# A change to a kernel

A Trainium2 kernel in raw Bass. Each change is traced through the code before it is run; then its result is given, and at the end why.

## The inputs

The reference program's inputs, by name, type and shape:

~~~text
L0_attn_hidden_states: float32 [8, 256, 128]
L0_attn_Wq: float32 [128, 128]
L0_attn_bq: float32 [128]
L0_attn_Wk: float32 [128, 128]
L0_attn_bk: float32 [128]
L0_attn_Wv: float32 [128, 128]
L0_attn_bv: float32 [128]
L0_attn_Wo: float32 [128, 128]
L0_attn_bo: float32 [128]
L0_attn_rel_k: float32 [41, 8]
L0_attn_rel_v: float32 [41, 8]
L0_ffn_gamma1: float32 [128]
L0_ffn_Wq: float32 [128, 128]
L0_ffn_bq: float32 [128]
L0_ffn_Wdown: float32 [128, 64]
L0_ffn_bdown: float32 [64]
L0_ffn_Wup: float32 [64, 256]
L0_ffn_bup: float32 [256]
L0_ffn_Wo: float32 [128, 128]
L0_ffn_bo: float32 [128]
L0_ffn_gamma2: float32 [128]
L0_ffn_Wg: float32 [128, 8]
L0_ffn_bg: float32 [8]
L0_ffn_We: float32 [8, 128, 128]
L1_attn_gamma: float32 [128]
L1_attn_w_q: float32 [128, 128]
L1_attn_w_kv: float32 [128, 256]
L1_attn_w_out: float32 [128, 128]
L1_ffn_gate_w: float32 [8, 128]
L1_ffn_gate_b: float32 [8]
L1_ffn_w1: float32 [8, 128, 176]
L1_ffn_b1: float32 [8, 176]
L1_ffn_w3: float32 [8, 128, 176]
L1_ffn_b3: float32 [8, 176]
L1_ffn_w2: float32 [8, 176, 128]
L1_ffn_b2: float32 [8, 128]
L1_ffn_sw1: float32 [128, 176]
L1_ffn_sb1: float32 [176]
L1_ffn_sw3: float32 [128, 176]
L1_ffn_sb3: float32 [176]
L1_ffn_sw2: float32 [176, 128]
L1_ffn_sb2: float32 [128]
~~~

## The kernel

This version passes the check below. Parts that the changes do not touch are left out, as marked.

~~~python
from contextlib import ExitStack
import concourse.bass as bass
from concourse import mybir
F32 = mybir.dt.float32
ALU = mybir.AluOpType
ACT = mybir.ActivationFunctionType
AX_X = mybir.AxisListType.X
P = 128
B = 8
S = 256
C = S // P
E = 128
H0, D0 = 16, 8
REL = 20
NREL = 2 * REL + 1
QI = P // H0
RT = S // QI
RTC = RT // C
PAIRS = RT // 2
L = 64
NE = 8
H1, D1 = 8, 16
HID = 176
REM = HID - P
NX = NE + 1
NR = NE // 2
SPARE = P - 2 * REM
NSH = -(-REM // SPARE)
NCH = NX + NR
LN_EPS = 1e-5
RMS_EPS = 1e-6
NORM_GUARD = 1e-24 / E
DEN_GUARD = 1e-5
TOP_K = 2
MT = 32
PER = P // MT
KB = 64
NKB = S // KB
NEAR = 32
WIN = KB + 2 * NEAR
TV0, TV1 = S - P - (REL // QI + 1) * QI, S + NEAR
TV = TV1 - TV0
CORNER = REL // QI + 1
TVC = (CORNER + 1) * QI
NP = NE // 2
START, PAIR0 = 0, 1
RESIDUAL = PAIR0 + 8
STEPS_PER_PAIR = 3
DVE_MOVES = 8
LAG_TURN, LAG_REL = 2, 4
WEIGH = PAIR0 + STEPS_PER_PAIR * (PAIRS + LAG_REL)
WEIGH_AT = (PAIR0 + STEPS_PER_PAIR * (PAIRS + 1), WEIGH)
BACK_AT = (WEIGH + 1, WEIGH + 3)
DIVIDE = WEIGH + 4
TURN_OUT, PROJECT_OUT = DIVIDE + 1, DIVIDE + 2
STEPS = PROJECT_OUT + 1
def counted(name, n):
    return [(name, k) for k in range(n)]
def once(*names):
    return [(name, 0) for name in names]
PREPARE = ["norm0", "scale0", "turn0", "project0", "split0", "blocks0"]
EARLY = (once("norm1", "root1", "scale1", "turn1", "down", "up")
# ... lines 63 to 68 left out
LATE = once("route", "rank") + counted("chunk", NCH + 2) + once("turn_rw") + counted("join", 1 + NP) + once("store")
PREPARE_STEPS = [50, 51, 52, 52, 55, 62]
LATE_STEPS = [2, 4, 4, 9, 12, 18, 20, 24, 33, 36, 39, 44, 48, 50, 51, 52, 52, 52, 56, 59, 61, 65, 66, 67]
EARLY_STEPS = [0, 0, 3, 5, 7, 10, 10, 10, 10, 13, 16, 19, 23, 25, 29, 31, 31, 32, 34, 38, 38, 41, 41, 44, 46,
               47, 47, 49, 50, 50, 50, 51, 52, 54, 54, 55, 58, 60, 61, 61, 61, 61, 61, 61, 61, 62, 62, 63,
               63, 63, 63, 64, 65, 65, 65, 66, 67]
PIECE_STEP = {**dict(zip(LATE, LATE_STEPS)), **dict(zip(EARLY, EARLY_STEPS))}
PREPARE_AT = [[x for x, at in zip(PREPARE, PREPARE_STEPS) if at == step] for step in range(STEPS)]
PIECES_AT = [[x for x in LATE + EARLY if PIECE_STEP[x] == step] for step in range(STEPS)]
assert PIECE_STEP[("join", 0)] <= PIECE_STEP[("out3", 0)]
LATE_SPAN = 41
W_COLS = [("ident", P), ("head_mask", H0), ("query_mask", QI), ("head_mask3", H1), ("earlier", NE * NE), ("half", P),
# ... lines 81 to 86 left out
R_COLS = [("bq_dh", E), ("bv", E), ("rv_first", D0), ("rv_last", D0), ("bo", E), ("fbq", E), ("fbkv", 2 * E), ("fbo", E),
          ("fbg", NE), ("gate_b", NE)]
def offsets(cols):
    out, at = {}, 0
    for name, n in cols:
        out[name] = (at, n)
        at += n
    return out, at
W_AT, W_N = offsets(W_COLS)
R_AT, R_N = offsets(R_COLS)
def build(nc, x_in, wpack, rpack, b2, relkT, relv, out):
    ctx = ExitStack()
    with ctx:
        def sb(name, *shape):
            return ctx.enter_context(nc.sbuf_tensor(name, list(shape), F32))
        def sem(name, per):
            return ctx.enter_context(nc.semaphore(name)), per
        def view(t, off, dims, p0=0, np_=P):
            a = t[:]
            row = a.ap[0][0]
            return bass.AP(a.tensor, p0 * row + off, [[row, np_]] + [list(d) for d in dims])
        def raised(signal, t, k):
            s, per = signal
            if isinstance(t, int):
                return s, max(t * per + k, 0)
            return s, t * per + max(k, 0)
        w = sb("w", P, W_N)
        r = sb("r", P, R_N)
        def wc(name, a=0, b=None, p0=0, p1=P):
            at, n = W_AT[name]
            return w[p0:p1, at + a:at + (n if b is None else b)]
        def rc(name):
            at, n = R_AT[name]
            return r[:, at:at + n]
        def rbc(name, copies):
            at, n = R_AT[name]
            return view(r, at, [[0, copies], [1, n]])
        ident = wc("ident")
        HH = H0 * H0
        b2s = sb("b2s", NX, E)
        expo = sb("expo", P, 8)
        half_root = sb("half_root", P, 1)
        TKN = 2 * S
# ... lines 130 to 141 left out
        qdh = sb("qdh", P, C, E)
        vraw = sb("vraw", P, C, E)
        V9 = H0 * (D0 + 1)
        v9 = sb("v9", P, 2 * C * V9 + MT)
        qbd = sb("qbd", P, RT // 2, P)
        qr = sb("qr", P, RT, P)
        nmx = sb("nmx", P, RT)
        pm = sb("pm", P, 3, 2, S)
        pT = sb("pT", P, RT, C, P)
        turn_mask = sb("turn_mask", P, QI)
        rvm = sb("rvm", P, 512)
        w2 = sb("w2", P, RT, D0)
        relo = sb("relo", P, C, E)
        oT = sb("oT", P, C, 512)
        rden = sb("rden", P, C, H0)
        on = sb("on", P, C, E)
        onT = sb("onT", P, S)
        x1 = sb("x1", P, C, E)
        st_b, mv_b, ve_b, rs_b = sb("st_b", P, C, 6), sb("mv_b", P, C, 2), sb("ve_b", P, 2, C), sb("rs_b", P, 2, C)
        xl = sb("xl", P, C, E)
        hh = sb("hh", P, C, E)
# ... lines 163 to 168 left out
        kv1 = sb("kv1", P, C, 2 * E)
        prod = sb("prod", P, C, H0 * H0 * D0)
        lg = sb("lg", P, C, H0 * H0)
        lmx = sb("lmx", P, C, H0)
        lsum = sb("lsum", P, C, H0)
        at1 = sb("at1", P, C, E)
        atT = sb("atT", P, S)
        o3, o3T = at1, atT
        y = sb("y", P, C, E)
        ysq = sb("ysq", P, E)
        ss = sb("ss", P, C)
        gl = sb("gl", P, C, NE)
        gmx, gsum = sb("gmx", P, C), sb("gsum", P, C)
        x2 = sb("x2", P, C, E)
        q3 = sb("q3", P, S)
        q3h = sb("q3h", P, H1, S)
        k3 = sb("k3", P, S)
        V17 = H1 * (D1 + 1)
        v17 = sb("v17", P, C * V17 + MT)
# ... lines 188 to 202 left out
        EK, EV = 2 * S + QI, S + NEAR + P
# ... lines 204 to 206 left out
        bank = [ctx.enter_context(nc.psum_tensor(f"bank{j}", [P, 512], F32)) for j in range(8)]
        b_t = bank[2:4]
        b_rv, b_o = bank[4], bank[5]
        b_s = [bank[0], b_o]
        b_p = bank[0]
        m0, m1 = bank[6], bank[7]
        d_qdh = nc.dram_tensor("d_qdh", [S, D0, H0], F32, kind="Internal").ap()
        d_w2 = nc.dram_tensor("d_w2", [RT, QI, H0, D0], F32, kind="Internal").ap()
        d_ev = nc.dram_tensor("d_ev", [EV, D0], F32, kind="Internal").ap()
        w_in0, w_in1, r_in, small_in = (sem(n, 16) for n in ("w_in0", "w_in1", "r_in", "small_in"))
        rel_in, tk_in, ev_out, tv_in = (sem(n, 16) for n in ("rel_in", "tk_in", "ev_out", "tv_in"))
        tables_ready = sem("tables_ready", 1)
        ones_set, rel_filled, w_folded = (sem(n, 1) for n in ("ones_set", "rel_filled", "w_folded"))
        x_loaded, xres_ready, ln_a, rstd_a, xn_ready = sem("x_loaded", 16), sem("xres_ready", 1), sem("ln_a", 5), sem("rstd_a", 1), sem("xn_ready", 1)
        xnT_ps, xnT_ready, qk_ps, v_ps = sem("xnT_ps", 1), sem("xnT_ready", 1), sem("qk_ps", 1), sem("v_ps", 1)
        qT_ready, kT_ready, qdh_ready, v_ready = sem("qT_ready", 1), sem("kT_ready", NKB), sem("qdh_ready", 1), sem("v_ready", 1)
        vraw_ready, v_off_ready = sem("vraw_ready", 1), sem("v_off_ready", 1)
        qdh_out, qr_in, qbd_ready = sem("qdh_out", 16), sem("qr_in", 16 * QI), sem("qbd_ready", 4)
        s_ps, max_ready, exp_ready = sem("s_ps", PAIRS), sem("max_ready", PAIRS), sem("exp_ready", PAIRS)
        pT_ps, pT_dve, pT_act = sem("pT_ps", PAIRS), sem("pT_dve", PAIRS // DVE_MOVES), sem("pT_act", PAIRS - PAIRS // DVE_MOVES)
        rv_ps, rv_masked, rv_sum = sem("rv_ps", 4), sem("rv_masked", 4), sem("rv_sum", 4)
        w2_out, relo_in = sem("w2_out", 16 * QI), sem("relo_in", 16)
        o_ps, oT_ready, back_ps = sem("o_ps", C), sem("oT_ready", C), sem("back_ps", C)
        o_steps, on_ready = sem("o_steps", 1), sem("on_ready", 1)
        onT_ps, onT_ready, wo_ps, x1_ready = sem("onT_ps", 1), sem("onT_ready", 1), sem("wo_ps", 1), sem("x1_ready", 1)
        ln_b, rstd_b, h_ready, hT_ps, hT_ready = sem("ln_b", 5), sem("rstd_b", 1), sem("h_ready", 1), sem("hT_ps", 1), sem("hT_ready", 1)
        qd_ps, dT_ready, q1_ready, kv_ps, kv_ready = sem("qd_ps", 1), sem("dT_ready", 1), sem("q1_ready", 1), sem("kv_ps", 1), sem("kv_ready", 1)
        xl_ready, res_b = sem("xl_ready", 1), sem("res_b", 1)
        qk_prod, qk_prod1, qk_sum, l_max, l_sub, l_exp = sem("qk_prod", 2), sem("qk_prod1", 1), sem("qk_sum", 4), sem("l_max", 1), sem("l_sub", 1), sem("l_exp", 1)
        l_sum, l_rec, pv_prod, pv_prod1, pv_sum, at_ready = sem("l_sum", 1), sem("l_rec", 1), sem("pv_prod", 2), sem("pv_prod1", 1), sem("pv_sum", 4), sem("at_ready", 1)
        atT_ps, atT_ready, fo_ps, y_ready = sem("atT_ps", 1), sem("atT_ready", 1), sem("fo_ps", 1), sem("y_ready", 1)
        y_sq, ss_eps, rstd_y, h2_ready = sem("y_sq", 2), sem("ss_eps", 1), sem("rstd_y", 1), sem("h2_ready", 1)
        h2T_ps, h2T_ready, g_ps = sem("h2T_ps", 1), sem("h2T_ready", 1), sem("g_ps", 1)
        g_steps, g_exp, gate_ready = sem("g_steps", 3), sem("g_exp", 1), sem("gate_ready", 3)
# ... lines 241 to 255 left out
        def late_bank(t, n):
            return bank[0] if late_banks(t) == 2 and n % 2 == 0 else bank[1]
        def late_banks(t):
            return 2 if isinstance(t, int) and t >= B - 2 else 1
        def turns(eng, prepare, attention, rest):
            def body(ta, tb, tc, more=True):
                for step in range(STEPS):
                    attention(ta, step)
                    if more:
                        for name in PREPARE_AT[step]:
                            prepare(ta + 1, name)
                    for name, n in PIECES_AT[step]:
                        t = tc if (name, n) in LATE else tb
                        if t is not None:
                            rest(t, name, n)
            for name in PREPARE:
# ... lines 272 to 275 left out
            with eng.Fori(3, B - 1) as t:
                body(t, t - 1, t - 2)
            body(B - 1, B - 2, B - 3, more=False)
            for n, piece in enumerate(EARLY):
                rest(B - 1, *piece)
# ... lines 281 to 285 left out
        def _(sp):
            n0 = W_AT["fWq"][0]
            sp.dma_start(xin[:], x_in[0].rearrange("(c p) e -> p c e", p=P)).then_inc(x_loaded[0], 16)
            sp.dma_start(w[:, 0:n0], wpack[:, 0:n0]).then_inc(w_in0[0], 16)
            sp.wait_ge(rel_filled[0], 1)
            for qi in range(QI):
                sp.dma_start(tk[qi * D0:(qi + 1) * D0, :], ek[0:D0, QI - 1 - qi:QI - 1 - qi + TKN]).then_inc(tk_in[0], 16)
            sp.wait_ge(rel_filled[0], 2)
            sp.dma_start(d_ev.rearrange("m d -> (m d)").rearrange("(a n) -> a n", a=1)[:, TV0 * D0:], ev[0:1, TV0 * D0:]).then_inc(ev_out[0], 16)
            sp.wait_ge(ev_out[0], 16)
            sp.dma_start(tv[:], bass.AP(d_ev.tensor, TV0 * D0, [[D0, P], [1, TV * D0]])).then_inc(tv_in[0], 16)
            def due(signal, t, k):
                value = t * signal[1] + k
                return signal[0], value if isinstance(value, int) else sp.snap(value)
            def met(mark):
                if not isinstance(mark[1], int) or mark[1] > 0:
                    sp.wait_ge(*mark)
            def rows(t, queries, scored, written):
                met(queries)
                met(scored)
                sp.dma_start(d_qdh.rearrange("(c p) d h -> p c (d h)", p=P), qdh[:]).then_inc(qdh_out[0], 16)
                met(written)
                for qi in range(QI):
                    dst = view(qr, qi * H0, [[P, RT], [1, H0]], qi * D0, D0)
                    src = d_qdh.rearrange("(r q) d h -> q d r h", q=QI)[qi]
                    sp.dma_start(dst, src).then_inc(qr_in[0], 16)
            def body(t, more=True):
                rel_sums, rel_written, on_before = due(rv_sum, t, 4), due(w2_out, t, 16 * QI), due(on_ready, t, 0)
                if more:
                    xn_before, xres_before = due(xn_ready, t, 1), due(xres_ready, t, 1)
                    marks = due(qdh_ready, t, 2), due(s_ps, t, PAIRS), due(qdh_out, t, 32)
                    at = (t + 1) * (S * E) if isinstance(t, int) else sp.snap((t + 1) * (S * E))
                    met(xn_before)
                    met(xres_before)
                    sp.dma_start(xin[:], bass.AP(x_in.tensor, at, [[E, P], [P * E, C], [1, E]])).then_inc(x_loaded[0], 16)
                    rows(t, *marks)
                met(rel_sums)
                met(on_before)
                for q in range(QI):
                    src = bass.AP(w2[:].tensor, q * RT * D0, [[QI * RT * D0, H0], [D0, RT], [1, D0]])
                    sp.dma_start(d_w2.rearrange("r q h d -> q h r d")[q], src).then_inc(w2_out[0], 16)
                met(rel_written)
                sp.dma_start(relo[:], d_w2.rearrange("(c r) q h d -> (r q) c (h d)", c=C)).then_inc(relo_in[0], 16)
            rows(0, due(qdh_ready, 0, 1), due(s_ps, 0, 0), due(qdh_out, 0, 16))
            sp.dma_start(w[:, n0:], wpack[:, n0:]).then_inc(w_in1[0], 16)
            body(0)
            body(1)
            body(2)
            with sp.Fori(3, B - 1) as t:
                body(t)
            body(B - 1, more=False)
            sp.wait_ge(stored[0], 16 * B)
        @block.scalar
        def _(act):
            copy, idn, exp = ACT.Copy, ACT.Identity, ACT.Exp
            act.dma_start(r[:], rpack.partition_broadcast(P)).then_inc(r_in[0], 16)
            act.dma_start(ek[0:D0, S - REL + QI - 1:S + REL + QI], relkT).then_inc(rel_in[0], 16)
            act.dma_start(ev[0:1, (S - 1 - REL) * D0:(S + REL) * D0], relv).then_inc(rel_in[0], 16)
            act.dma_start(b2s[:], b2).then_inc(small_in[0], 16)
            def evict(t, ps, k, done, src, dst, free=None):
                act.wait_ge(*raised(ps, t, k))
                if free:
                    act.wait_ge(*raised(*free))
                act.activation(dst, src, copy).then_inc(done[0], 1)
            def prepare(t, name):
                if name == "turn0":
# ... lines 352 to 363 left out
            def attention(t, step):
                if step == START:
                    act.wait_ge(*raised(vraw_ready, t, 1))
                    act.wait_ge(*raised(o_ps, t, 0))
                    act.activation(view(v9, 0, [[V9, C], [D0 + 1, H0], [1, D0]]), view(vraw, 0, [[E, C], [D0, H0], [1, D0]]),
                                   copy).then_inc(v_ready[0], 1)
                elif PAIR0 <= step < WEIGH:
                    p, part = divmod(step - PAIR0, STEPS_PER_PAIR)
                    if part == 0 and p < PAIRS:
                        weights(t, p)
                    elif part == 2 and 0 <= p - LAG_TURN < PAIRS and (p - LAG_TURN) % DVE_MOVES:
                        move_pT(t, p - LAG_TURN)
                if step in WEIGH_AT:
                    c = WEIGH_AT.index(step)
                    evict(t, o_ps, c + 1, oT_ready, b_o[:], oT[:, c], (back_ps, t, c + 1 - C))
                elif step == TURN_OUT:
                    evict(t, onT_ps, 1, onT_ready, b_o[:, 0:S], onT[:], (wo_ps, t, 0))
            def weights(t, p):
                act.wait_ge(*raised(max_ready, t, p + 1))
                act.wait_ge(*raised(pT_ps, t, p - 2))
                for j in range(2):
                    a = act.activation(pm[:, p % 3, j], b_s[p % 2][:, j * S:(j + 1) * S], exp,
                                       bias=nmx[:, 2 * p + j:2 * p + j + 1])
                a.then_inc(exp_ready[0], 1)
            def move_pT(t, p):
                act.wait_ge(*raised(pT_ps, t, p + 1))
                if p <= DVE_MOVES:
                    act.wait_ge(*raised(o_ps, t, 0))
                src = view(b_t[p % 2], 0, [[P, 2 * C], [1, H0], [H0, QI]])
                dst = view(pT, 2 * p * C * P, [[P, 2 * C], [QI, H0], [1, QI]])
                act.activation(dst, src, copy).then_inc(pT_act[0], 1)
            def rest(t, name, n):
                if name == "turn1":
                    if isinstance(t, int):
# ... lines 398 to 403 left out
                elif name == "soft":
                    act.wait_ge(*raised(l_sub, t, 1))
                    act.activation(lg[:], lg[:], exp, scale=float(D0) ** -0.5).then_inc(l_exp[0], 1)
                elif name == "turn_mix":
                    evict(t, atT_ps, 1, atT_ready, m0[:, 0:S], atT[:], (fo_ps, t, 0))
                elif name == "out1":
                    act.wait_ge(*raised(y_ready, t, 1))
                    for c in range(C):
                        act.wait_ge(*raised(y_sq, t, c))
                        act.activation(ysq[:], y[:, c], ACT.Square, accum_out=ss[:, c:c + 1]).then_inc(y_sq[0], 1)
                elif name == "turn2":
                    evict(t, h2T_ps, 1, h2T_ready, m0[:, 0:S], h2T[:], (we_ps, t, 0))
                elif name == "gate":
                    act.wait_ge(*raised(g_steps, t, 3))
                    act.activation(gl[:], gl[:], exp).then_inc(g_exp[0], 1)
                elif name == "turn3":
                    evict(t, h3T_ps, 1, h3T_ready, m0[:, 0:S], h3T[:], (v3_ps, t, 0))
                elif name == "qkv3":
                    act.wait_ge(*raised(qk3_ps, t, 1))
                    act.wait_ge(*raised(s3_ps, t, 0))
                    act.wait_ge(*raised(q3h_ready, t, 0))
                    act.activation(q3[:], m1[:, 0:S], copy)
                    act.activation(k3[:], m1[:, S:2 * S], copy).then_inc(qk3_ready[0], 1)
                elif name == "sum3":
                    act.wait_ge(*raised(vsum_ps, t, 1))
                    act.wait_ge(*raised(o3_den, t, 0))
                    act.activation(vsum[:], m1[:, 0:V17], copy).then_inc(vsum_ready[0], 1)
                elif name == "taylor":
                    act.wait_ge(*raised(o3_ps, t, 0))
                    act.wait_ge(*raised(s3_ps, t, n + 1))
                    act.activation(sq[:, n], (m0, m1)[n % 2][:], ACT.Square, scale=0.5 ** 0.5,
                                   bias=half_root[:]).then_inc(sq_ready[0], 1)
                elif name == "keep3":
# ... lines 437 to 459 left out
        def _(pool):
# ... lines 461 to 469 left out
            def prepare(t, name):
                if name == "norm0":
                    pool.wait_ge(*raised(ln_a, t, 5))
                    pool.wait_ge(*raised(xn_ready, t, 0))
                    g.tensor_tensor(rs_a[:], ve_a[:], expo[:, 0:C], ALU.pow).then_inc(rstd_a[0], 1)
                elif name == "blocks0":
                    if isinstance(t, int):
                        pool.wait_ge(w_in0[0], 16)
                    pool.wait_ge(*raised(qT_ready, t, 1))
                    block_queries(t, 0)
                    block_queries(t, 1)
# ... lines 481 to 495 left out
            def block_queries(t, k):
                pool.wait_ge(*raised(s_ps, t, 4 * (k - 1)))
                n = RT // 4
                g.tensor_tensor(view(qbd, k % 2 * n * P, [[P, n], [H0, QI], [1, H0]]),
                                view(qT, k * n * QI, [[QI, n], [1, QI], [0, H0]]),
                                view(w, W_AT["head_mask"][0], [[0, n], [0, QI], [1, H0]]),
                                ALU.mult).then_inc(qbd_ready[0], 1)
            def rest(t, name, n):
                if name == "root1":
                    pool.wait_ge(*raised(ln_b, t, 5))
                    pool.wait_ge(*raised(h_ready, t, 0))
                    g.tensor_tensor(rs_b[:], ve_b[:], view(expo, 0, [[0, 2], [1, C]]), ALU.pow).then_inc(rstd_b[0], 1)
                elif name == "scale1":
                    pool.wait_ge(*raised(xl_ready, t, 1))
                    pool.wait_ge(*raised(y_ready, t, 0))
                    g.tensor_tensor(xl[:], xl[:], rbc("fbo", C), ALU.add).then_inc(res_b[0], 1)
                elif name == "dot" and n != 3:
                    c, heads = n // 2, H0 if n == 0 else H0 // 2
                    pool.wait_ge(*raised(kv_ready, t, 1))
                    pool.wait_ge(*raised(o3_ps, t, 0))
                    g.tensor_tensor(view(prod, c * HH * D0, [[H0 * D0, heads], [D0, H0], [1, D0]]),
                                    view(q1, c * E, [[D0, heads], [0, H0], [1, D0]]),
                                    view(kv1, c * 2 * E, [[0, heads], [D0, H0], [1, D0]]), ALU.mult).then_inc(qk_prod[0], 1)
                elif name == "mix" and n != 3:
                    c, heads = n // 2, H0 if n == 0 else H0 // 2
                    pool.wait_ge(*raised(l_exp, t, 1))
                    g.tensor_tensor(view(prod, c * HH * D0, [[H0 * D0, heads], [H0, D0], [1, H0]]),
                                    view(lg, c * HH, [[H0, heads], [0, D0], [1, H0]]),
                                    view(kv1, c * 2 * E + E, [[0, heads], [H0, D0], [1, H0]]), ALU.mult).then_inc(pv_prod[0], 1)
                elif name == "root2":
                    pool.wait_ge(*raised(ss_eps, t, 1))
                    pool.wait_ge(*raised(h2_ready, t, 0))
                    g.tensor_tensor(rs_b[:, 0], ve_b[:, 0], expo[:, 0:C], ALU.pow).then_inc(rstd_y[0], 1)
                elif name == "turn2":
                    pool.wait_ge(*raised(y_ready, t, 1))
                    pool.wait_ge(*raised(x3_ready, t, 0))
                    g.tensor_tensor(x2[:], x1[:], y[:], ALU.add).then_inc(x1_sum[0], 1)
                elif name == "norm3":
                    pool.wait_ge(*raised(var_c, t, 2))
                    g.tensor_tensor(rs_b[:, 0], ve_b[:, 0], expo[:, 0:C], ALU.pow).then_inc(rstd_c[0], 1)
                elif name == "qkv3":
                    pool.wait_ge(*raised(qk3_ready, t, 1))
                    pool.wait_ge(*raised(s3_ps, t, 0))
                    for h in range(0, H1, 2):
                        g.tensor_tensor(q3h[:, h:h + 2], view(q3, 0, [[0, 2], [1, S]]),
                                        view(w, W_AT["head_mask3"][0] + h, [[1, 2], [0, S]]), ALU.mult).then_inc(q3h_ready[0], 1)
                elif name == "norm4":
                    pool.wait_ge(*raised(ln_d, t, 5))
                    g.tensor_tensor(rs_b[:, 0], ve_b[:, 0], expo[:, 0:C], ALU.pow).then_inc(rstd_d[0], 1)
                elif name == "store":
                    pool.wait_ge(*raised(eo_acc, t, C * NX))
                    pool.dma_start(out[t].rearrange("(c p) e -> p c e", p=P), xo[:]).then_inc(stored[0], 16)
# ... lines 548 to 550 left out
        def _(dve):
            v = nc.vector
            scale0 = float(D0) ** -0.5
            def fill_ends():
                dve.wait_ge(rel_in[0], 32)
                lo, hi = S - REL + QI - 1, S + REL + QI
                v.tensor_copy(view(hu, 0, [[1, lo]], 0, D0), view(hu, lo, [[0, lo]], 0, D0))
                v.tensor_copy(view(hu, hi, [[1, EK - hi]], 0, D0), view(hu, hi - 1, [[0, EK - hi]], 0, D0)).then_inc(rel_filled[0], 1)
                lo, hi = S - 1 - REL, S + REL
                v.tensor_copy(view(prod, TV0 * D0, [[D0, lo - TV0], [1, D0]], 0, 1), view(prod, lo * D0, [[0, lo - TV0], [1, D0]], 0, 1))
                v.tensor_copy(view(prod, hi * D0, [[D0, EV - hi], [1, D0]], 0, 1),
                              view(prod, (hi - 1) * D0, [[0, EV - hi], [1, D0]], 0, 1)).then_inc(rel_filled[0], 1)
            def fold_scales():
                dve.wait_ge(w_in0[0], 16)
                dve.wait_ge(r_in[0], 16)
                for n in ("WqT", "WqT_dh", "bq"):
                    v.tensor_scalar(wc(n), wc(n), scale0, None, ALU.mult)
                v.tensor_tensor(bkf[:], wc("bk"), wc("rk_first"), ALU.add)
                v.tensor_tensor(bkl[:], wc("bk"), wc("rk_last"), ALU.add)
                v.tensor_scalar(rc("bq_dh"), rc("bq_dh"), scale0, None, ALU.mult).then_inc(w_folded[0], 1)
                dve.wait_ge(w_folded[0], 1)
                dve.wait_ge(ones_set[0], 1)
            def rel_tables():
                dve.wait_ge(tk_in[0], 16 * QI)
                dve.wait_ge(tv_in[0], 16)
                at, n = S - KB + QI - NEAR, KB // QI
                k = QI * D0
                v.tensor_scalar(view(tkw, 0, [[WIN, n], [1, NEAR]], 0, k), view(tk, at, [[QI, n], [1, NEAR]], 0, k),
                                tk[:, 0:1], None, ALU.subtract)
                v.tensor_scalar(view(tkw, NEAR, [[WIN, n], [1, WIN - NEAR]], 0, k), view(tk, at + NEAR, [[QI, n], [1, WIN - NEAR]], 0, k),
                                tk[:, TKN - 1:TKN], None, ALU.subtract)
                for dst, x, end in ((tv_right, S, "rv_last"), (tv_left, TV0, "rv_first")):
                    a = v.tensor_tensor(view(dst, 0, [[D0, TVC], [1, D0]]), view(tv, (x - TV0) * D0, [[D0, TVC], [1, D0]]),
                                        view(r, R_AT[end][0], [[0, TVC], [1, D0]]), ALU.subtract)
                for q in range(QI):
                    a = v.tensor_reduce(turn_mask[:, QI - 1 - q:QI - q], view(w, W_AT["ident"][0] + q, [[QI, H0]]), AX_X, ALU.add)
                a.then_inc(tables_ready[0], 1)
            def fold_gains():
                dve.wait_ge(w_in1[0], 16)
                for n, gain in (("fWq", "gamma1"), ("fWdown", "gamma1"), ("fWg", "gamma2"), ("fWe", "gamma2"),
                                ("aWq", "gamma3"), ("aWk", "gamma3"), ("aWv", "gamma3")):
                    v.tensor_scalar(wc(n), wc(n), wc(gain), None, ALU.mult)
                v.tensor_scalar(wc("b1"), wc("b1"), 0.5, None, ALU.mult).then_inc(w_folded[0], 1)
                dve.wait_ge(w_folded[0], 2)
            def moments(t, src, st, mv, ve, steps):
                for c in range(C):
                    a = v.bn_stats(st[:, c], src[:, c])
                a.then_inc(steps[0], 1)
                dve.wait_ge(*raised(steps, t, 1))
# ... lines 600 to 607 left out
                return v.tensor_scalar(ve, mv[:, :, 1], 1 / E, LN_EPS, ALU.mult, ALU.add)
            def normed(dst, src, mv, rs):
                for c in range(C):
                    a = v.tensor_scalar(dst[:, c], src[:, c], mv[:, c, 0:1], rs[:, c:c + 1], ALU.subtract, ALU.mult)
                return a
            def prepare(t, name):
                if name == "norm0":
                    dve.wait_ge(*raised(x_loaded, t, 16))
                    moments(t, xin, st_a, mv_a, ve_a[:], ln_a).then_inc(ln_a[0], 1)
                    if isinstance(t, int) and t == 0:
                        fill_ends()
                elif name == "scale0":
                    dve.wait_ge(*raised(rstd_a, t, 1))
                    dve.wait_ge(*raised(xnT_ps, t, 0))
                    normed(xn, xin, mv_a, rs_a).then_inc(xn_ready[0], 1)
                    if isinstance(t, int) and t == 0:
                        fold_scales()
                elif name == "split0":
# ... lines 626 to 631 left out
            def attention(t, step):
                if step == START:
                    if isinstance(t, int) and t == 0:
                        rel_tables()
                elif PAIR0 <= step < WEIGH:
                    p, part = divmod(step - PAIR0, STEPS_PER_PAIR)
                    if part == 0 and p < PAIRS:
                        dve.wait_ge(*raised(s_ps, t, p + 1))
                        dve.wait_ge(*raised(exp_ready, t, 0))
                        v.tensor_reduce(nmx[:, 2 * p:2 * p + 2], b_s[p % 2][:].rearrange("p (j k) -> p j k", j=2),
                                        AX_X, ALU.max, negate=True).then_inc(max_ready[0], 1)
                    elif part == 1 and p >= LAG_REL and (p - LAG_REL) % 4 == 3:
                        rel_values(t, (p - LAG_REL) // 4)
                    elif part == 2 and 0 <= p - LAG_TURN < PAIRS and (p - LAG_TURN) % DVE_MOVES == 0:
                        move_pT(t, p - LAG_TURN)
                elif step == DIVIDE:
                    dve.wait_ge(*raised(back_ps, t, C))
                    o4 = [view(b_t[c], 0, [[MT, H0], [1, D0]]) for c in range(C)]
                    dve.wait_ge(*raised(on_ready, t, 0))
                    for c in range(C):
                        v.reciprocal(rden[:, c], view(b_t[c], D0, [[MT, H0]]))
                    dve.wait_ge(*raised(relo_in, t, 16))
                    for c in range(C):
                        a = v.tensor_tensor(view(on, c * E, [[D0, H0], [1, D0]]), o4[c], view(relo, c * E, [[D0, H0], [1, D0]]), ALU.add)
# ... lines 656 to 658 left out
                    v.tensor_tensor(view(on, 0, [[E, C], [D0, H0], [1, D0]]), view(on, 0, [[E, C], [D0, H0], [1, D0]]),
                                    view(rden, 0, [[H0, C], [1, H0], [0, D0]]), ALU.mult).then_inc(on_ready[0], 1)
                elif step == PROJECT_OUT:
                    dve.wait_ge(*raised(wo_ps, t, 1))
                    dve.wait_ge(*raised(xres_ready, t, 1))
                    dve.wait_ge(*raised(x1_sum, t, 0))
                    v.tensor_tensor(x1[:], b_rv[:, 0:C * E].rearrange("p (c e) -> p c e", c=C), xres[:], ALU.add).then_inc(x1_ready[0], 1)
            def move_pT(t, q):
                dve.wait_ge(*raised(pT_ps, t, q + 1))
                if q == 0:
                    dve.wait_ge(*raised(o_ps, t, 0))
                    dve.wait_ge(*raised(rv_ps, t, 0))
                v.tensor_copy(view(pT, 2 * q * C * P, [[P, 2 * C], [QI, H0], [1, QI]]),
                              view(b_t[q % 2], 0, [[P, 2 * C], [1, H0], [H0, QI]])).then_inc(pT_dve[0], 1)
            def rel_values(t, k):
                dve.wait_ge(*raised(rv_ps, t, k + 1))
                dve.wait_ge(*raised(rv_sum, t, k))
                v.tensor_tensor(rvm[:].rearrange("p (r q d) -> p r q d", r=8, q=QI),
                                b_rv[:].rearrange("p (r q d) -> p r q d", r=8, q=QI),
                                view(turn_mask, 0, [[0, 8], [1, QI], [0, D0]]), ALU.mult).then_inc(rv_masked[0], 1)
                dve.wait_ge(*raised(rv_masked, t, k + 1))
                if k == 0:
                    dve.wait_ge(*raised(w2_out, t, 0))
                v.tensor_reduce(w2[:, 8 * k:8 * k + 8, :], view(rvm, 0, [[QI * D0, 8], [1, D0], [D0, QI]]), AX_X, ALU.add).then_inc(rv_sum[0], 1)
            def rest(t, name, n):
                if name == "norm1":
                    if isinstance(t, int) and t == 0:
                        fold_gains()
                    dve.wait_ge(*raised(x1_ready, t, 1))
                    moments(t, x1, st_b, mv_b, ve_b[:, 0], ln_b)
                    v.tensor_scalar(ve_b[:, 1], mv_b[:, :, 1], (1.0 + RMS_EPS) / E, LN_EPS * RMS_EPS, ALU.mult, ALU.add).then_inc(ln_b[0], 1)
                elif name == "scale1":
                    dve.wait_ge(*raised(rstd_b, t, 1))
# ... lines 692 to 699 left out
                elif name == "up":
                    dve.wait_ge(*raised(kv_ps, t, 1))
                    dve.wait_ge(*raised(pv_prod, t, 0))
                    v.tensor_tensor(kv1[:], m1[:].rearrange("p (c e) -> p c e", c=C), rbc("fbkv", C), ALU.add).then_inc(kv_ready[0], 1)
                elif name == "dot" and n == 3:
                    c, at = n // 2, n % 2 * HH // 2
                    dve.wait_ge(*raised(kv_ready, t, 1))
# ... lines 707 to 710 left out
                elif name == "dot_sum":
                    c, at = n // 2, n % 2 * HH // 2
                    if n == 3:
                        dve.wait_ge(*raised(qk_prod1, t, 1))
                    else:
                        dve.wait_ge(*raised(qk_prod, t, 2 - c))
                    v.tensor_reduce(lg[:, c, at:at + HH // 2], view(prod, (c * HH + at) * D0, [[D0, HH // 2], [1, D0]]),
                                    AX_X, ALU.add).then_inc(qk_sum[0], 1)
                elif name == "soft":
                    dve.wait_ge(*raised(qk_sum, t, 2 * C))
                    v.tensor_reduce(lmx[:], view(lg, 0, [[H0, C * H0], [1, H0]]), AX_X, ALU.max).then_inc(l_max[0], 1)
                    dve.wait_ge(*raised(l_max, t, 1))
                    v.tensor_tensor(view(lg, 0, [[H0, C * H0], [1, H0]]), view(lg, 0, [[H0, C * H0], [1, H0]]),
                                    view(lmx, 0, [[1, C * H0], [0, H0]]), ALU.subtract).then_inc(l_sub[0], 1)
                elif name == "soft_sum":
                    dve.wait_ge(*raised(l_exp, t, 1))
                    v.tensor_reduce(lsum[:], view(lg, 0, [[H0, C * H0], [1, H0]]), AX_X, ALU.add).then_inc(l_sum[0], 1)
                    dve.wait_ge(*raised(l_sum, t, 1))
                    v.reciprocal(lsum[:], lsum[:]).then_inc(l_rec[0], 1)
# ... lines 730 to 735 left out
                elif name == "mix_sum":
# ... lines 737 to 741 left out
                    v.tensor_reduce(at1[:, c, n % 2 * E // 2:(n % 2 + 1) * E // 2], view(prod, (c * HH + at) * D0, [[H0, E // 2], [1, H0]]),
                                    AX_X, ALU.add).then_inc(pv_sum[0], 1)
                elif name == "mix_scale":
                    dve.wait_ge(*raised(pv_sum, t, 2 * C))
# ... lines 746 to 753 left out
                elif name == "root2":
                    dve.wait_ge(*raised(y_sq, t, 2))
                    v.tensor_scalar(ve_b[:, 0], ss[:], 1.0 / E, RMS_EPS, ALU.mult, ALU.add).then_inc(ss_eps[0], 1)
                elif name == "scale2":
                    dve.wait_ge(*raised(rstd_y, t, 1))
# ... lines 759 to 762 left out
                elif name == "gate":
                    dve.wait_ge(*raised(g_ps, t, 1))
                    v.tensor_tensor(gl[:], m1[:, 0:C * NE].rearrange("p (c e) -> p c e", c=C), rbc("fbg", C), ALU.add).then_inc(g_steps[0], 1)
                    dve.wait_ge(*raised(g_steps, t, 1))
                    v.tensor_reduce(gmx[:], gl[:], AX_X, ALU.max).then_inc(g_steps[0], 1)
                    dve.wait_ge(*raised(g_steps, t, 2))
                    v.tensor_tensor(gl[:], gl[:], view(gmx, 0, [[1, C], [0, NE]]), ALU.subtract).then_inc(g_steps[0], 1)
                elif name == "gate_norm":
                    dve.wait_ge(*raised(g_exp, t, 1))
                    v.tensor_reduce(gsum[:], gl[:], AX_X, ALU.add).then_inc(gate_ready[0], 1)
                    dve.wait_ge(*raised(gate_ready, t, 1))
                    v.reciprocal(gsum[:], gsum[:]).then_inc(gate_ready[0], 1)
# ... lines 775 to 829 left out
                elif name == "route":
                    dve.wait_ge(*raised(r_ps, t, 1))
                    lgt = late_bank(t, 1)[:, 0:C * NE].rearrange("p (c e) -> p c e", c=C)
                    v.tensor_reduce(smx[:], lgt, AX_X, ALU.max).then_inc(r_steps[0], 1)
                    dve.wait_ge(*raised(r_steps, t, 1))
                    v.tensor_tensor(sc[:], lgt, view(smx, 0, [[1, C], [0, NE]]), ALU.subtract).then_inc(r_steps[0], 1)
                elif name == "rank":
                    dve.wait_ge(*raised(r_exp, t, 1))
                    v.tensor_reduce(ssum[:], sc[:], AX_X, ALU.add).then_inc(sc_steps[0], 1)
                    dve.wait_ge(*raised(sc_steps, t, 1))
                    v.reciprocal(ssum[:], ssum[:]).then_inc(sc_steps[0], 1)
# ... lines 841 to 849 left out
                    dve.wait_ge(*raised(sc_steps, t, 5))
                    v.tensor_tensor(tied[:], tied[:], view(w, W_AT["earlier"][0], [[0, C], [NE, NE], [1, NE]]), ALU.mult).then_inc(sc_steps[0], 1)
                    dve.wait_ge(*raised(sc_steps, t, 6))
                    v.tensor_tensor(above[:], above[:], tied[:], ALU.add).then_inc(sc_steps[0], 1)
                    dve.wait_ge(*raised(sc_steps, t, 7))
                    v.tensor_reduce(rank[:], above[:], AX_X, ALU.add).then_inc(sc_steps[0], 1)
                    dve.wait_ge(*raised(sc_steps, t, 8))
                    dve.wait_ge(*raised(rwT_ps, t, 0))
# ... lines 858 to 868 left out
                elif name == "join":
                    src = late_bank(t, n + 1)
                    dve.wait_ge(*raised(eo_ps, t, n + 1))
                    if n == 0:
                        dve.wait_ge(*raised(rw_ready, t, 1))
                        dve.wait_ge(*raised(stored, t, 0))
                        for c in range(C):
                            v.tensor_tensor(xo[:, c], src[:, c * 2 * E:c * 2 * E + E], x3[:, c], ALU.add).then_inc(eo_acc[0], 1)
                    else:
                        for j in range(2):
# ... lines 879 to 885 left out
        def _(pe):
            mm = nc.tensor.matmul
            def turned(bank_, src):
                for c in range(C):
                    a = nc.tensor.transpose(bank_[:, c * P:(c + 1) * P], src[:, c], ident)
                return a
            def chunk(ap, c):
                return ap[:, c * P:(c + 1) * P]
            def pT_wait(t, p):
                if p % DVE_MOVES:
                    pe.wait_ge(*raised(pT_act, t, p - p // DVE_MOVES))
                else:
                    pe.wait_ge(*raised(pT_dve, t, p // DVE_MOVES + 1))
# ... lines 899 to 915 left out
            def attention(t, step):
# ... lines 917 to 934 left out
                elif step == TURN_OUT:
                    pe.wait_ge(*raised(on_ready, t, 1))
                    turned(b_o, on).then_inc(onT_ps[0], 1)
                elif step == PROJECT_OUT:
# ... lines 939 to 942 left out
            def weigh(t, c):
# ... lines 944 to 950 left out
                for i in range(H0 // PER):
                    for kc in range(C):
                        for j in range(PER):
                            h = i * PER + j
                            v0 = (kc + C * (kc != c)) * V9 + h * (D0 + 1)
                            a = mm(b_o[j * MT:(j + 1) * MT, i * P:(i + 1) * P], v9[:, v0:v0 + MT],
                                   view(pT, (c * RTC * C + kc) * P + h * QI, [[C * P, RTC], [1, QI]]),
                                   start=i == 0 and kc == 0, stop=kc == C - 1, skip_group_check=True, tile_position=(0, j * MT))
                a.then_inc(o_ps[0], 1)
            def turn_back(t, c):
                pe.wait_ge(*raised(oT_ready, t, c + 1))
                pT_wait(t, PAIRS - C + c)
                for i in range(H0 // PER):
                    a = nc.tensor.transpose(b_t[c][:, i * P:(i + 1) * P], oT[:, c, i * P:(i + 1) * P], ident)
                a.then_inc(back_ps[0], 1)
            def scores(t, p):
# ... lines 967 to 977 left out
                for j in range(2):
                    i = 2 * p + j
                    mm(b_s[p % 2][:, j * S:(j + 1) * S], qbd[:, i % (RT // 2)], kT[:, u], start=True, stop=False, skip_group_check=True)
                    a = mm(b_s[p % 2][:, j * S + lo:j * S + hi], qr[:, i], tkw[:, KB // QI - 1 - i % (KB // QI), lo - at:hi - at],
                           start=False, stop=True, skip_group_check=True)
                a.then_inc(s_ps[0], 1)
            def turn_weights(t, p):
                pe.wait_ge(*raised(exp_ready, t, p + 1))
                pT_wait(t, p - 2)
                for j in range(2):
                    for kc in range(C):
                        a = nc.tensor.transpose(b_t[p % 2][:, (j * 2 + kc) * P:(j * 2 + kc + 1) * P],
                                                chunk(pm[:, p % 3, j], kc), ident)
                a.then_inc(pT_ps[0], 1)
            def relative_values(t, p):
                pT_wait(t, p)
                if p % 4 == 0:
                    pe.wait_ge(*raised(rv_masked, t, p // 4))
                    pe.wait_ge(*raised(x1_ready, t, 0))
                for j in range(2):
                    i = 2 * p + j
                    c = i // RTC
                    at = i % 8 * QI * D0
                    n = QI * D0 * (2 if i % 8 < 7 else 1)
                    x = S - QI - i % RTC * QI - TV0
                    corner = RTC - CORNER <= i < RTC + CORNER
                    a = mm(b_rv[:, at:at + n], pT[:, i, c], tv[:, x * D0:x * D0 + n], start=True, stop=not corner)
                    if corner:
                        other = (RTC - 1 - i if c == 0 else RTC + CORNER - 1 - i) * QI * D0
                        a = mm(b_rv[:, at:at + n], pT[:, i, 1 - c], (tv_right, tv_left)[c][:, other:other + n], start=False, stop=True)
                if p % 4 == 3:
                    a.then_inc(rv_ps[0], 1)
            def rest(t, name, n):
                if name == "turn1":
# ... lines 1012 to 1027 left out
                elif name == "turn_mix":
                    pe.wait_ge(*raised(at_ready, t, 1))
                    turned(m0, at1).then_inc(atT_ps[0], 1)
                elif name == "out1":
                    pe.wait_ge(*raised(atT_ready, t, 1))
# ... lines 1033 to 1127 left out
                elif name == "join":
# ... lines 1129 to 1133 left out
                    if n >= late_banks(t):
                        before = n - late_banks(t)
                        pe.wait_ge(*raised(eo_acc, t, C + 2 * C * before))
                    for c in range(C):
                        o = dst[:, c * 2 * E:(c + 1) * 2 * E]
# ... lines 1139 to 1152 left out
def kernel(**inputs):
# ... lines 1154 to 1159 left out
    def tall(x):
        return np.concatenate([x, np.zeros((P - x.shape[0], x.shape[1]), f)])
    def by_chunk(first, last):
        allx = np.concatenate([first, last[..., None, :]], -2)
        out = np.zeros((*allx.shape[:-2], NCH, P), f)
        out[..., :NX, :] = allx[..., :P]
        for e in range(NE):
            out[..., NX + e // 2, e % 2 * REM:e % 2 * REM + REM] = allx[..., e, P:]
        for k in range(NSH):
            rest = allx[..., NE, P + k * SPARE:P + (k + 1) * SPARE]
            out[..., NX + k, 2 * REM:2 * REM + rest.shape[-1]] = rest
        return out
# ... lines 1172 to 1183 left out
    parts = {
# ... lines 1185 to 1192 left out
        "rk_first": col(np.tile(a["L0_attn_rel_k"][0], H0)), "rk_last": col(np.tile(a["L0_attn_rel_k"][-1], H0)),
# ... lines 1194 to 1221 left out
    for name, x in arrays.items():
        x = np.ascontiguousarray(x)
        maps[name + "_dram"] = x
        args.append(nc.dram_tensor(name + "_dram", x.shape, F32, kind="ExternalInput").ap())
    args.append(nc.dram_tensor("out_dram", (B, S, E), F32, kind="ExternalOutput").ap())
# ... lines 1227 to 1230 left out
~~~

## The check

Each version is built for the chip and then run in the instruction-level simulator with its race detector on. The run must end, and the outputs must be finite and agree with the reference within bounds. A version can fail by a data race, a semaphore race, a deadlock, NaN or inf, wrong values, a read of memory that it has not written, or a refusal by the build. The simulator fills memory that was never written with NaN and refuses most reads of bytes that still belong to an earlier tile. The race detector takes semaphore waits and drains, with what follows from them, as order. Queue order serves between TensorE's matmuls and transposes, except in the row-tile case below; on another engine it does not order a compute instruction's write after an earlier compute instruction's read, whatever the distance. It also counts as data races, when nothing orders them, two engines on one PSUM bank and 32-partition quadrant, reads included; two matmuls from different row tiles of one tiling mode into one bank and quadrant; and two Pool instructions in which different Q7 cores both read or both write the same 16 partitions, the cores being counted from each operand's start partition. A wait on an engine's compute instruction covers its earlier compute instructions. Most reads of SBUF or PSUM bytes last written under another tensor's name are refused, padding included.

## Change 1, to the kernel above

~~~diff
--- before.py
+++ after.py
@@ -148,9 +148,7 @@
         nmx = sb("nmx", P, RT)
         pm = sb("pm", P, 3, 2, S)
         pT = sb("pT", P, RT, C, P)
-        turn_mask = sb("turn_mask", P, QI)
-        rvm = sb("rvm", P, 512)
-        w2 = sb("w2", P, RT, D0)
+        rvs = sb("rvs", P, RT // 2, QI * D0)
         relo = sb("relo", P, C, E)
         oT = sb("oT", P, C, 512)
         rden = sb("rden", P, C, H0)
@@ -175,7 +173,7 @@
         atT = sb("atT", P, S)
         o3, o3T = at1, atT
         y = sb("y", P, C, E)
-        ysq = sb("ysq", P, E)
+        ysq = at1[:, 0]
         ss = sb("ss", P, C)
         gl = sb("gl", P, C, NE)
         gmx, gsum = sb("gmx", P, C), sb("gsum", P, C)
@@ -224,8 +222,8 @@
         qdh_out, qr_in, qbd_ready = sem("qdh_out", 16), sem("qr_in", 16 * QI), sem("qbd_ready", 4)
         s_ps, max_ready, exp_ready = sem("s_ps", PAIRS), sem("max_ready", PAIRS), sem("exp_ready", PAIRS)
         pT_ps, pT_dve, pT_act = sem("pT_ps", PAIRS), sem("pT_dve", PAIRS // DVE_MOVES), sem("pT_act", PAIRS - PAIRS // DVE_MOVES)
-        rv_ps, rv_masked, rv_sum = sem("rv_ps", 4), sem("rv_masked", 4), sem("rv_sum", 4)
-        w2_out, relo_in = sem("w2_out", 16 * QI), sem("relo_in", 16)
+        rv_ps, rv_kept = sem("rv_ps", 4), sem("rv_kept", 4)
+        w2_out, relo_in = sem("w2_out", 16 * QI * C), sem("relo_in", 16)
         o_ps, oT_ready, back_ps = sem("o_ps", C), sem("oT_ready", C), sem("back_ps", C)
         o_steps, on_ready = sem("o_steps", 1), sem("on_ready", 1)
         onT_ps, onT_ready, wo_ps, x1_ready = sem("onT_ps", 1), sem("onT_ready", 1), sem("wo_ps", 1), sem("x1_ready", 1)
@@ -310,7 +308,7 @@
                     src = d_qdh.rearrange("(r q) d h -> q d r h", q=QI)[qi]
                     sp.dma_start(dst, src).then_inc(qr_in[0], 16)
             def body(t, more=True):
-                rel_sums, rel_written, on_before = due(rv_sum, t, 4), due(w2_out, t, 16 * QI), due(on_ready, t, 0)
+                rel_kept, rel_written, on_before = [due(rv_kept, t, 2 * c + 2) for c in range(C)], due(w2_out, t, 16 * QI * C), due(on_ready, t, 0)
                 if more:
                     xn_before, xres_before = due(xn_ready, t, 1), due(xres_ready, t, 1)
                     marks = due(qdh_ready, t, 2), due(s_ps, t, PAIRS), due(qdh_out, t, 32)
@@ -319,11 +317,13 @@
                     met(xres_before)
                     sp.dma_start(xin[:], bass.AP(x_in.tensor, at, [[E, P], [P * E, C], [1, E]])).then_inc(x_loaded[0], 16)
                     rows(t, *marks)
-                met(rel_sums)
                 met(on_before)
-                for q in range(QI):
-                    src = bass.AP(w2[:].tensor, q * RT * D0, [[QI * RT * D0, H0], [D0, RT], [1, D0]])
-                    sp.dma_start(d_w2.rearrange("r q h d -> q h r d")[q], src).then_inc(w2_out[0], 16)
+                row = RT // 2 * QI * D0
+                for c in range(C):
+                    met(rel_kept[c])
+                    for q in range(QI):
+                        src = bass.AP(rvs[:].tensor, q * row + (QI - 1 - q) * D0, [[QI * row, H0], [QI * D0, RTC], [1, D0]])
+                        sp.dma_start(d_w2.rearrange("(c r) q h d -> c q h r d", c=C)[c, q], src).then_inc(w2_out[0], 16)
                 met(rel_written)
                 sp.dma_start(relo[:], d_w2.rearrange("(c r) q h d -> (r q) c (h d)", c=C)).then_inc(relo_in[0], 16)
             rows(0, due(qdh_ready, 0, 1), due(s_ps, 0, 0), due(qdh_out, 0, 16))
@@ -373,6 +373,10 @@
                         weights(t, p)
                     elif part == 2 and 0 <= p - LAG_TURN < PAIRS and (p - LAG_TURN) % DVE_MOVES:
                         move_pT(t, p - LAG_TURN)
+                if PAIR0 <= step < WEIGH:
+                    p, part = divmod(step - PAIR0, STEPS_PER_PAIR)
+                    if part == 1 and p >= LAG_REL and (p - LAG_REL) % 4 == 3:
+                        keep_relative(t, (p - LAG_REL) // 4)
                 if step in WEIGH_AT:
                     c = WEIGH_AT.index(step)
                     evict(t, o_ps, c + 1, oT_ready, b_o[:], oT[:, c], (back_ps, t, c + 1 - C))
@@ -385,6 +389,13 @@
                     a = act.activation(pm[:, p % 3, j], b_s[p % 2][:, j * S:(j + 1) * S], exp,
                                        bias=nmx[:, 2 * p + j:2 * p + j + 1])
                 a.then_inc(exp_ready[0], 1)
+            def keep_relative(t, k):
+                act.wait_ge(*raised(rv_ps, t, k + 1))
+                if k < 2:
+                    act.wait_ge(*raised(w2_out, t, 0))
+                else:
+                    act.wait_ge(*raised(w2_out, t, 16 * QI))
+                act.activation(view(rvs, k % 2 * 512, [[1, 512]]), b_rv[:], copy).then_inc(rv_kept[0], 1)
             def move_pT(t, p):
                 act.wait_ge(*raised(pT_ps, t, p + 1))
                 if p <= DVE_MOVES:
@@ -410,7 +421,7 @@
                     act.wait_ge(*raised(y_ready, t, 1))
                     for c in range(C):
                         act.wait_ge(*raised(y_sq, t, c))
-                        act.activation(ysq[:], y[:, c], ACT.Square, accum_out=ss[:, c:c + 1]).then_inc(y_sq[0], 1)
+                        act.activation(ysq, y[:, c], ACT.Square, accum_out=ss[:, c:c + 1]).then_inc(y_sq[0], 1)
                 elif name == "turn2":
                     evict(t, h2T_ps, 1, h2T_ready, m0[:, 0:S], h2T[:], (we_ps, t, 0))
                 elif name == "gate":
@@ -582,8 +593,6 @@
                 for dst, x, end in ((tv_right, S, "rv_last"), (tv_left, TV0, "rv_first")):
                     a = v.tensor_tensor(view(dst, 0, [[D0, TVC], [1, D0]]), view(tv, (x - TV0) * D0, [[D0, TVC], [1, D0]]),
                                         view(r, R_AT[end][0], [[0, TVC], [1, D0]]), ALU.subtract)
-                for q in range(QI):
-                    a = v.tensor_reduce(turn_mask[:, QI - 1 - q:QI - q], view(w, W_AT["ident"][0] + q, [[QI, H0]]), AX_X, ALU.add)
                 a.then_inc(tables_ready[0], 1)
             def fold_gains():
                 dve.wait_ge(w_in1[0], 16)
@@ -640,8 +649,6 @@
                         dve.wait_ge(*raised(exp_ready, t, 0))
                         v.tensor_reduce(nmx[:, 2 * p:2 * p + 2], b_s[p % 2][:].rearrange("p (j k) -> p j k", j=2),
                                         AX_X, ALU.max, negate=True).then_inc(max_ready[0], 1)
-                    elif part == 1 and p >= LAG_REL and (p - LAG_REL) % 4 == 3:
-                        rel_values(t, (p - LAG_REL) // 4)
                     elif part == 2 and 0 <= p - LAG_TURN < PAIRS and (p - LAG_TURN) % DVE_MOVES == 0:
                         move_pT(t, p - LAG_TURN)
                 elif step == DIVIDE:
@@ -670,16 +677,6 @@
                     dve.wait_ge(*raised(rv_ps, t, 0))
                 v.tensor_copy(view(pT, 2 * q * C * P, [[P, 2 * C], [QI, H0], [1, QI]]),
                               view(b_t[q % 2], 0, [[P, 2 * C], [1, H0], [H0, QI]])).then_inc(pT_dve[0], 1)
-            def rel_values(t, k):
-                dve.wait_ge(*raised(rv_ps, t, k + 1))
-                dve.wait_ge(*raised(rv_sum, t, k))
-                v.tensor_tensor(rvm[:].rearrange("p (r q d) -> p r q d", r=8, q=QI),
-                                b_rv[:].rearrange("p (r q d) -> p r q d", r=8, q=QI),
-                                view(turn_mask, 0, [[0, 8], [1, QI], [0, D0]]), ALU.mult).then_inc(rv_masked[0], 1)
-                dve.wait_ge(*raised(rv_masked, t, k + 1))
-                if k == 0:
-                    dve.wait_ge(*raised(w2_out, t, 0))
-                v.tensor_reduce(w2[:, 8 * k:8 * k + 8, :], view(rvm, 0, [[QI * D0, 8], [1, D0], [D0, QI]]), AX_X, ALU.add).then_inc(rv_sum[0], 1)
             def rest(t, name, n):
                 if name == "norm1":
                     if isinstance(t, int) and t == 0:
@@ -992,7 +989,7 @@
             def relative_values(t, p):
                 pT_wait(t, p)
                 if p % 4 == 0:
-                    pe.wait_ge(*raised(rv_masked, t, p // 4))
+                    pe.wait_ge(*raised(rv_kept, t, p // 4))
                     pe.wait_ge(*raised(x1_ready, t, 0))
                 for j in range(2):
                     i = 2 * p + j
~~~

### Trace

**1. Diff, hunk by hunk.**
- `turn_mask`, `rvm` and `w2` go. `rvs` [128, 16, 64] comes in SBUF, 4 KiB per partition.
- `ysq` becomes `at1[:, 0]`.
- `rv_masked` and `rv_sum` become `rv_kept` (4 per item). `w2_out` counts 16*8*2 = 256 per item.
- SP `body`: two waits `rel_kept[c]`, and 16 DMAs from `rvs` to `d_w2` instead of 8 from `w2`.
- ACT `attention`: `keep_relative` at part 1.
- ACT `keep_relative`: waits on `rv_ps` and `w2_out`, copies bank 4 to half `k % 2` of `rvs`.
- ACT `out1`: the new name for `ysq`.
- DVE: the `turn_mask` reduces, the `rel_values` call and its body go.
- PE `relative_values`: waits on `rv_kept`.

**2. Constants.** QI = 128/16 = 8, RT = 256/8 = 32, RTC = 16, PAIRS = 16. WEIGH = 1 + 3*(16+4) = 61. SBUF per partition changes by +4096 for `rvs`, -32 for `turn_mask`, -2048 for `rvm`, -1024 for `w2` and -512 for `ysq`, which is +480 bytes. The growth is small, but whether it still fits needs a sum over all the SBUF tensors, which is not made here.

**3. Does the DMA pick the right diagonal?** The old mask set column `QI - 1 - q` on partitions p with p % 8 = q. The new source starts at `q * row + (QI - 1 - q) * D0`, where row = 16*64 = 1024 is exactly the row of `rvs`. Dim 0 steps 8 rows over 16 heads, then come 16 blocks of 64 and 8 values. For q = 0 it reads block 7 of partitions 0, 8, ..., 120. For q = 7 it reads block 0 of partitions 7, 15, ..., 127. Later dims stay in the row: 15*64 + 56 + 7 = 1023 at most. The destination `[c, q]` is h, r, d = 16, 16, 8. The addressing is right.

**4. Is the ACT copy legal and complete?** It reads all 512 fp32 of bank 4 and writes 512 fp32 to SBUF. k = 0 and 2 take offset 0, and k = 1 and 3 take offset 512. ScalarE may read PSUM and write SBUF. Matmul i writes columns i % 8 * 64, and i = 8k..8k+7 fill the bank before `rv_ps` reaches k + 1. Both halves are written before `rel_kept[0]` at 2. Operands are sound.

**5. Can `w2_out` be met by the wrong DMAs?** k = 2 waits for 256t + 128. The c = 1 DMAs of item t are behind `met(rel_kept[1])`, that is 4t + 4, which needs keep 3. So only the eight c = 0 DMAs can bring the value to 256t + 128, and all of them must land. k = 0 waits for 256t, the whole previous item. The count is unambiguous.

**6. Can bank 4 be overwritten while ACT reads it?** PE waits for `rv_kept` 4t + p//4 before the group's first matmul. For p = 4 that is keep 0, for p = 12 keep 2. `x1_ready` covers the DVE read in `PROJECT_OUT`. This access is ordered.

**7. Does the added ACT wait have its producer ahead of it?** The calls happen where part = 1 and (p - 4) % 4 = 3, so p = 4k + 7 and step = 1 + 3p + 1 = 12k + 23. That gives steps 23, 35, 47 and 59. At step 47 of item 0, k = 2 runs `act.wait_ge(*raised(w2_out, t, 16 * QI))`, so w2_out >= 128.

The producer is SP's `body(0)`, in this order:
- `met(xn_before)`, 1; `met(xres_before)`, 1; the x load of item 1.
- `rows(t, *marks)` with `due(qdh_ready, t, 2)`, so qdh_ready >= 2, then s_ps >= 16, then qdh_out >= 32.
- Only after these, `met(on_before)`, `met(rel_kept[0])` and the w2 DMAs.

**8. When does `qdh_ready` reach 2?** Its count is one per item, and `rows(0, due(qdh_ready, 0, 1), ...)` uses the value 1 for item 0. The value 2 thus needs item 1's preparation. In `turns`, `prepare(ta + 1, name)` runs by `PREPARE_STEPS = [50, 51, 52, 52, 55, 62]`: norm0 at 50, scale0 at 51, turn0 and project0 at 52, split0 at 55. All of these come after step 47 in each engine's program.

Does that chain pass through ACT? ACT's `prepare` opens with `if name == "turn0"`, whose body is left out. DVE's printed branches go norm0, scale0, then directly split0, so DVE does not evict `xnT`. Pool cannot read PSUM. The turned xn therefore reaches SBUF through ACT's turn0, at step 52, behind the blocked wait at 47; ACT's queue does not pass a waiting instruction.

**9. Could PE get round it?** ACT's finished moves at step 47 are those of part-2 steps up to 45, which are pairs up to p = 14 - 2 = 12. Pair 13 would be moved at step 48 by ACT (13 % 8 != 0). PE's `turn_weights(t, 15)` has `pT_wait(t, 13)`, so PE cannot finish the attention work either. PE's own step order in `attention` is left out, but nothing there can supply an ACT eviction.

The cycle for item 0 is: ACT step 47 waits for w2_out 128 → SP must issue the c = 0 DMAs → SP is in `rows` waiting for qdh_ready 2 → item 1's projection needs xnT → ACT step 52, behind ACT step 47. The old code did not have this edge, because DVE waited on `w2_out` only at k == 0, for the previous item's DMAs.

**10. Are the first keeps reached?** k = 0 and 1 at steps 23 and 35 wait for w2_out 0 and rv_ps 1 and 2, which depend on pairs 0 to 7, moved long before. So the run reaches step 47, and nothing in items before it is stopped by the change.

**11. Remaining places.** `tables_ready` now rides on the last `tensor_tensor` of the loop, so `a` is defined and covers the earlier ones. `ysq` over `at1[:, 0]`: ACT's write waits on `y_ready`, which follows fo_ps, atT_ready and atT_ps, hence the PE reads of `at1`. The second Square waits on `y_sq` t*2 + 1. DVE's root2 waits for both squares before its later writes of `o3`. No read of the overwritten `at1` is printed after it. `relo` still waits for all 256 of the item.

**12. Weighing.** Addressing, counts and the bank handover hold. The wait for 128 in `keep_relative` closes a cycle with SP's program order, on every schedule and already in item 0. No race is seen ahead of it. The forecast is a hang.

Verdict before the run: it deadlocks (chance of passing: 4 in 100).

### Result

The version deadlocked.

~~~text
DeadlockException: Deadlock detected!
simulate(): machine quiescent with 8 timeline(s) still parked — deadlock:
  Core 0: ACT waits for SP, SP waits for DVE, DVE waits for PE, PE waits for ACT.
  The program has branches, so an instruction said to be still to come may never run.
  Core 0: ACT is stuck at I-401 (Activation, kernel.py:398): w2_out (Sem138) is 0 and must be >= 128. SP I-95 (DMACopy, kernel.py:326) would add 16, but comes 10 instructions after I-83, where SP is stuck; 79 more instructions would add to it.
  Core 0: SP is stuck at I-83 (EventSemaphore, just before kernel.py:304): qdh_ready (Sem123) is 1 and must be >= 2. DVE I-2304 (TensorTensor, kernel.py:637) would add 1, but comes 1 instruction after I-2303, where DVE is stuck; 3 more instructions would add to it.
  Core 0: DVE is stuck at I-2303 (EventSemaphore, just before kernel.py:637): v_ps (Sem120) is 1 and must be >= 2. PE I-4660 (Matmult, kernel.py:911) would add 1, but comes 57 instructions after I-4595, where PE is stuck; 3 more instructions would add to it.
  Core 0: PE is stuck at I-4595 (EventSemaphore, just before kernel.py:1001): rv_kept (Sem137) is 2 and must be >= 3. ACT I-401 (Activation, kernel.py:398) would add 1, but ACT is stuck at it; 17 more instructions would add to it.
  Core 0: PL is stuck at I-1889 (EventSemaphore, just before kernel.py:510): qT_ready (Sem121) is 1 and must be >= 2. ACT I-415 (Activation, kernel.py:358) would add 1, but comes 8 instructions after I-401, where ACT is stuck; 3 more in
~~~

## Trying a fix

Steps 7 and 8 found it: ACT I-401 wants `w2_out` 128 from SP I-95, behind SP I-83 at `qdh_ready` 2. DVE waits for `v_ps` 2; PE closes the cycle at `rv_kept` 3, not step 9's `pT_wait`. SP must send the c = 0 DMAs before `rows`.

~~~diff
--- before.py
+++ after.py
@@ -314,11 +314,12 @@
                     marks = due(qdh_ready, t, 2), due(s_ps, t, PAIRS), due(qdh_out, t, 32)
                     at = (t + 1) * (S * E) if isinstance(t, int) else sp.snap((t + 1) * (S * E))
-                    met(xn_before)
-                    met(xres_before)
-                    sp.dma_start(xin[:], bass.AP(x_in.tensor, at, [[E, P], [P * E, C], [1, E]])).then_inc(x_loaded[0], 16)
-                    rows(t, *marks)
                 met(on_before)
                 row = RT // 2 * QI * D0
                 for c in range(C):
+                    if more and c == C - 1:
+                        met(xn_before)
+                        met(xres_before)
+                        sp.dma_start(xin[:], bass.AP(x_in.tensor, at, [[E, P], [P * E, C], [1, E]])).then_inc(x_loaded[0], 16)
+                        rows(t, *marks)
                     met(rel_kept[c])
                     for q in range(QI):
~~~

The c = 0 DMAs now need only `on_ready` t and `rv_kept` 4t + 2, reached at step 35, so step 47 can pass. The x load moves behind them but is first needed at step 50. The c = 1 DMAs still follow keep 3, so the counts stay unambiguous. The remaining risk is a second fault hidden behind the hang, such as the `ysq` overlay meeting a left-out access of `at1`. Chance of passing: 85 in 100.

The patched version passed the check.

The run bears out the cycle and the cure: the wait for 128 stays, and the c = 0 DMAs, which read from both halves of `rvs`, still land before keep 2 reuses it. The patch gives up an early x load, which now follows the c = 0 DMAs. The forecast's "need only" is too narrow, as those DMAs also stand behind every earlier wait in SP's queue, from item 1 on the previous body's `met(rel_written)` among them. The `ysq` overlay was not tested alone, and the patched version was not run on a chip.

## Why change 1 failed

The deciding rule comes from the code and the message: each engine stops at its wait, and each missing increment stands behind another stopped wait. Before the change `w2` held a whole item, so its writer had to wait only for an earlier item's DMAs. A chip would hang too (not run there). The Trainium skill's "Debugging Trainium Hangs" names an unsatisfiable set of semaphore waits as a cause.

The trace in hindsight. Steps 7 and 8 decided it, and both hold. Recounted: 12k + 23 gives 47 for k = 2, and the SBUF growth is 480 bytes.

Step 8 rested on left-out lines for ACT's `turn0`, by elimination. The message supports an ACT part in the preparation: I-415, 8 instructions after I-401, would raise `qT_ready`. Step 9 left PE's order open; the wait that stopped PE is one that step 6 had quoted as a bank guard. The trace named no second fault, and the patched version showed none.

To carry over. When a change shrinks a buffer so that it is reused within an item, and adds a wait for the DMAs that drain it, read the issuing queue from its top to those DMAs, and check that no wait before them needs, directly or through other engines, work that the waiting engine does only at or after its own wait.
